# A change to a kernel

A Trainium2 kernel in raw Bass. Each change is traced through the code before it is run; then its result is given, and at the end why.

## The inputs

The reference program's inputs, by name, type and shape:

~~~text
x: float32 [16, 128, 256]
ctx_1024: float32 [16, 128, 256]
mask_1x1xSxS2_ik0: int32 [1, 1, 128, 128]
mask_BxS2_bk0: bool [16, 128]
L0_xattn_wq_w: float32 [256, 256]
L0_xattn_wq_b: float32 [256]
L0_xattn_wk_w: float32 [256, 256]
L0_xattn_wk_b: float32 [256]
L0_xattn_wv_w: float32 [256, 256]
L0_xattn_wv_b: float32 [256]
L0_xattn_out_w: float32 [256, 256]
L0_xattn_out_b: float32 [256]
L0_ffn_w_gate: float32 [8, 256]
L0_ffn_w1: float32 [8, 256, 128]
L0_ffn_w2: float32 [8, 128, 256]
L0_ffn_w3: float32 [8, 256, 128]
L0_ffn_sw1: float32 [256, 256]
L0_ffn_sw2: float32 [256, 256]
L0_ffn_sw3: float32 [256, 256]
L0_ffn_expert_bias: float32 [8]
L1_ffn_router_kernel_DE: float32 [256, 8]
L1_ffn_kernel_gating_EDF: float32 [8, 256, 512]
L1_ffn_kernel_up_EDF: float32 [8, 256, 512]
L1_ffn_kernel_down_EFD: float32 [8, 512, 256]
L2_xattn_Wq: float32 [256, 256]
L2_xattn_bq: float32 [256]
L2_xattn_Wk: float32 [256, 256]
L2_xattn_bk: float32 [256]
L2_xattn_Wv: float32 [256, 256]
L2_xattn_bv: float32 [256]
L2_xattn_Wo: float32 [256, 256]
L2_xattn_bo: float32 [256]
L2_ffn_kernel: float32 [256, 256]
L2_ffn_bias: float32 [256]
L2_ffn_a: float32 [256, 16]
L2_ffn_b: float32 [16, 256]
L3_xattn_Wk1: float32 [256, 256]
L3_xattn_Wq1: float32 [256, 256]
L3_xattn_Wv1: float32 [256, 256]
L3_xattn_Wk2: float32 [256, 256]
L3_xattn_Wq2: float32 [256, 256]
L3_xattn_Wv2: float32 [256, 256]
L3_xattn_W1: float32 [256, 256]
L3_xattn_b1: float32 [256]
L3_xattn_W2: float32 [256, 256]
L3_xattn_b2: float32 [256]
L3_xattn_gamma: float32 [256]
L3_xattn_beta: float32 [256]
L3_ffn_gate_w: float32 [8, 256]
L3_ffn_w1: float32 [8, 1024, 256]
L3_ffn_w2: float32 [8, 256, 1024]
L3_ffn_w3: float32 [8, 1024, 256]
~~~

## The kernel

This version passes the check below. Parts that the changes do not touch are left out, as marked.

~~~python
from contextlib import ExitStack
import concourse.bass as bass
from concourse import mybir
P = 128
TILES = 16
T = 4
GROUPS = TILES // T
STREAMS = 2
TS = T // STREAMS
FIRST = TILES - T
D = 256
KC = D // P
H = 16
HD = D // H
E = 8
# ... lines 16 to 19 left out
MOE_TILES = 2 * NTOK // SLOT + E - 1
SPARE = E * REGION
HID0 = 128
# ... lines 23 to 25 left out
HIDS = {1: 512, 3: 1024}
# ... lines 27 to 35 left out
AX = mybir.AxisListType.X
RMAX = bass.bass_isa.ReduceOp.max
ds = bass.ds
# ... lines 39 to 45 left out
class BankPlan:
    def __init__(self):
        self.done = [0] * 8
        self.ring = 0
        self.acc = 0
# ... lines 51 to 68 left out
        plan = {key: (b, base, per[b], k) for key, (b, base, k) in table.items()}
# ... lines 70 to 72 left out
def job(plan, key, turn):
    b, base, per, k = plan[key]
    return b, turn * per + (base + k + 1)
class Waits:
    def __init__(self, engine):
        self.engine = engine
        self.plan = None
    def at_least(self, sem, plan, key, turn, more):
        b, n = job(plan, key, turn)
        _, base, _, k = plan[key]
        if self.plan is not plan:
            self.plan, self.had = plan, {}
        if self.had.get(b, -1) < base + k + more:
            self.had[b] = base + k + more
# ... lines 87 to 93 stand in the diff
    pre = bp.phase([("wab", 0), ("wab", 1), ("bo",)], 1)
    k1 = [("cT", 0), ("cT", 1), ("kT", 0), ("kT", 1)] + [("v", t) for t in range(T)]
    k1 += [("xT0", 0), ("xT0", 1), ("qT", 0), ("qT", 1)]
# ... lines 97 to 122 left out
    at, mid = k1.index(("xT1", 0)), k1.index(("up", 2))
# ... lines 124 to 128 left out
    jr = bp.phase([("ow",)] + [("gu", t) for t in range(T)] + [("hs",)], GROUPS)
# ... lines 130 to 174 left out
    at = k3.index(("xT7", 0))
# ... lines 176 to 179 left out
    with ctx:
        def sb(name, shape, dt=F32):
            return ctx.enter_context(nc.sbuf_tensor(name, shape, dt))
        sems = {}
        def sem(name):
            if name not in sems:
                sems[name] = ctx.enter_context(nc.semaphore(name))
            return sems[name]
        bank = [ctx.enter_context(nc.psum_tensor(f"bank{b}", [P, 512], F32)) for b in range(8)]
        bank_full = [sem(f"bank_full{b}") for b in range(8)]
        bank_empty = [sem(f"bank_empty{b}") for b in range(8)]
        xs_dram = nc.dram_tensor("expert_rows_in", ((SPARE + 1) * SLOT, D), F32, kind="Internal").ap()
        ys_dram = nc.dram_tensor("expert_rows_out", ((SPARE + 1) * SLOT, D), F32, kind="Internal").ap()
        X = sb("x_stream", [P, TILES * D])
# ... lines 194 to 203 left out
        causal16 = sb("causal16", [P, H, H])
# ... lines 205 to 218 left out
        BIG = sb("work", [P, 12288])
        KB, SB = 3, 4
        kEO = BIG[:, 0:2048].rearrange("p (c a n) -> p c a n", c=KC, a=2)
        SBIAS = BIG[:, 2048:3072].bitcast(BF16).rearrange("p (r c a k) -> p r c a k", r=4, c=KC, a=2)
        SC = BIG[:, 3072:3072 + 1024 * SB].rearrange("p (b h k) -> p b h k", b=SB, h=8)
        PT = BIG[:, 7168:7168 + 1024 * KB].rearrange("p (b h q) -> p b h q", b=KB, h=8)
        ZERO = sb("zero", [P, D])
# ... lines 226 to 231 stand in the diff
        CKM = sb("k_bias_by_parity", [P, KC, 2])
        LGA = sb("router0_logits", [P, TILES * E])
        cT = sb("ctx_cols", [P, KC, T * P])
# ... lines 235 to 242 left out
        SPAN = sb("span", [P, H, P])
        PRD = [PRDA[:, :], SPAN[:, 8:16, :].rearrange("p h k -> p (h k)")]
        NQ = SPAN[:, 0:8, :].rearrange("p h k -> p (h k)").rearrange("p (t n) -> p t n", t=T)
        EXTRA = sb("extra", [P, 3072])
# ... lines 247 to 252 left out
        MX16 = sb("row_max16", [P, T * H])
        RC16 = sb("row_rec16", [P, T * H])
# ... lines 255 to 257 left out
        SRC = sb("source_row", [P, TILES * 2 * E])
        WV = sb("choice_weight", [P, TILES * 2])
# ... lines 260 to 293 left out
        OHS = BIG[:, 2176:2688].rearrange("p (a n) -> p a n", a=2 * T)
        OWS = BIG[:, 2688:3200].rearrange("p (t n) -> p t n", t=T)
        OWT = BIG[:, 3200:3712].rearrange("p (t n) -> p t n", t=T)
        GT = BIG[:, 3712:4224]
        SGR = BIG[:, 4224:5248].rearrange("p (t k n) -> p t k n", t=T, k=2)
        HR = BIG[:, 5248:6272].rearrange("p (a n) -> p a n", a=2 * T)
        HS = BIG[:, 6272:6336]
        EO = BIG[:, 6336:6592]
# ... lines 302 to 327 left out
        def per_tile(ps, n=D):
# ... lines 329 to 339 left out
        xg = lambda g, t: X[:, ds((T * g + t) * D, D)]
        xgroup = lambda g: X[:, ds(g * T * D, T * D)].rearrange("p (t n) -> p t n", t=T)
        def bc(ap, n):
            return ap.unsqueeze(len(ap.shape)).to_broadcast(list(ap.shape) + [n])
        def rep(ap, n, at=1):
            s = list(ap.shape)
            return ap.unsqueeze(at).to_broadcast(s[:at] + [n] + s[at:])
# ... lines 347 to 358 left out
        def score_products(tt, dst, t, k):
            nk = PAIRBLK[k]
            q = NQ[:, t, :].rearrange("p (h d) -> p h d", h=H)
            kv = CG2[:, t, :].rearrange("p (k d) -> p k d", k=H)
# ... lines 363 to 369 stand in the diff
        def _(sp):
            def load_x(g, name):
                sp.dma_start(xgroup(g), x_in[ds(g * T, T), :, :].rearrange("t p n -> p t n")).then_inc(sem(name), 16)
            load_x(0, "x0_loaded")
            for dst, src in consts:
                sp.dma_start(dst, src).then_inc(sem("const_loaded"), 16)
# ... lines 376 to 382 stand in the diff
                load_x(g, "x_loaded")
            sp.wait_ge(sem("zero_set"), 1)
            for i in range(zrows.shape[0]):
                sp.dma_start(zrows[i, :, :].rearrange("p (r d) -> p r d", d=D), rep(ZERO[:, :], ZCHUNK)).then_inc(sem("lists_zeroed"), 16)
            def ctx_loads():
                b, n = job(j1, ("cT", 1), 0)
                sp.wait_ge(bank_full[b], n + 1)
                sp.dma_start(CG[:, :, :], ctx_in[T:2 * T, :, :].rearrange("t p n -> p t n")).then_inc(sem("ctx_loaded"), 16)
                with sp.Fori(1, GROUPS - 1) as g:
# ... lines 392 to 404 stand in the diff
                    sp.dma_start(yrows[i, :, :].rearrange("p (r d) -> p r d", d=D), rep(ZERO[:, :], ZCHUNK)).then_inc(sem("results_zeroed"), 16)
            def experts(layer):
                wsrc = ins[f"moe{layer}"]
# ... lines 408 to 410 left out
                def load_up(u, j):
                    e = sp.value_load(tile_e[0:1, ds(j, 1)], min_val=0, max_val=E - 1)
                    sp.dma_start(WB[u][:, 0:split], wsrc[ds(e, 1), :, 0:split].rearrange("a p n -> p (a n)")).then_inc(sem(f"up_loaded{u}"), 16)
                def load_down(u, j):
                    e = sp.value_load(tile_e[0:1, ds(j, 1)], min_val=0, max_val=E - 1)
                    sp.dma_start(WB[u][:, split:width], wsrc[ds(e, 1), :, split:width].rearrange("a p n -> p (a n)")).then_inc(sem(f"down_loaded{u}"), 16)
                def load_rows(u, j):
                    r = sp.value_load(tile_r[0:1, ds(j, 1)], min_val=0, max_val=SPARE)
                    sp.dma_start(XS[:, u, :], xs_dram[ds(r * SLOT, SLOT), :]).then_inc(sem(f"rows_loaded{u}"), 16)
# ... lines 420 to 423 left out
                def store(plan, turn, u, j, i):
# ... lines 425 to 431 left out
                    sp.dma_start(ys_dram[ds(r * SLOT, SLOT), :], YS[:, u, :]).then_inc(sem(f"y_stored{u}"), 16)
                first, start, loop, end = (moe[layer][kind][1] for kind in ("first", "start", "loop", "end"))
# ... lines 434 to 453 left out
                sp.wait_ge(sem("rows_sent"), 16 * 2 * TILES * (1 if layer == 1 else 2))
# ... lines 455 to 460 left out
                if layer == 1:
                    sp.sem_inc(sem("norm_rows_free"), 1)
                    for dst, src in w3loads:
                        sp.dma_start(dst, src).then_inc(sem("w3_loaded"), 16)
                    sp.dma_start(CG[:, :, :], ctx_in[0:T, :, :].rearrange("t p n -> p t n")).then_inc(sem("ctx_loaded"), 16)
# ... lines 466 to 477 left out
            sp.dma_start(CG[:, :, :], ctx_in[T:2 * T, :, :].rearrange("t p n -> p t n")).then_inc(sem("ctx_loaded"), 16)
            with sp.Fori(0, GROUPS - 2) as i:
                b, n = job(j3, ("cT", 1), i)
                sp.wait_ge(bank_full[b], n + 1)
                sp.dma_start(CG[:, :, :], ctx_in[ds((i + 2) * T, T), :, :].rearrange("t p n -> p t n")).then_inc(sem("ctx_loaded"), 16)
# ... lines 483 to 488 left out
            with sp.Fori(0, GROUPS) as g:
                sp.wait_ge(sem("x_final"), PRIMED + g + 1)
                sp.dma_start(out[ds(g * T, T), :, :].rearrange("t p n -> p t n"), xgroup(g)).then_inc(sem("out_stored"), 16)
            sp.wait_ge(sem("out_stored"), 16 * GROUPS)
        @block.tensor
        def _(pe):
# ... lines 495 to 508 left out
            def cols(plan, g, name, w, src):
                for m in range(KC):
                    ps, b = fill(plan, g, (name, m))
                    for c in range(KC):
                        last = mm(ps[:, :], w[:, c, m * P:(m + 1) * P], src[:, c, :], c == 0, c == KC - 1)
                    last.then_inc(bank_full[b], 1)
# ... lines 515 to 534 left out
            def list_ranks(plan, g, turn):
# ... lines 536 to 538 left out
                    for s in range(t + 1):
                        mm(ps[:, t * E:(t + 1) * E], tri[:, :] if s == t else ones[:, :], SEL[:, s, :], s == 0, s == t)
                for s in range(T):
# ... lines 542 to 548 stand in the diff
                logits(plan, turn, "lg1", Wr[1], kT)
            def phase1(plan, turn, g, prev):
                pe.wait_ge(sem("ctx_loaded"), 16 * (g + 1))
# ... lines 552 to 556 left out
                pe.wait_ge(sem("normed"), 2 * g + 1)
# ... lines 558 to 564 left out
                for a, i in att_order:
                    t, j, u, w = i // 2, i % 2, i % KB, i % SB
                    if a == "s":
# ... lines 568 to 570 left out
                        for m in range(KC):
                            for x in range(2):
                                rows = slice(32 * (2 * j + x), 32 * (2 * j + x) + 32)
# ... lines 574 to 610 left out
                pe.wait_ge(sem("normed"), 2 * g + 2)
# ... lines 612 to 638 left out
            def routed_start():
                pe.wait_ge(sem("choices_counted"), 1)
                ps, b = fill(jr0, 0, ("cnt",))
                mm(ps[:, 0:E], ones[:, :], SEL[:, 0, :]).then_inc(bank_full[b], 1)
                pe.wait_ge(sem("first_rows_spread"), 2)
                ps, b = fill(jr0, 0, ("gt",))
                for e in range(E):
                    for c in range(KC):
                        last = mm(ps[:, 0:256], XE[:, c, P * e:P * e + P], W13[:, c, 256 * e:256 * e + 256],
                                  e == 0 and c == 0, e == E - 1 and c == KC - 1)
                last.then_inc(bank_full[b], 1)
                ready(jr0, 0, ("gt",))
            def routed(g):
                pe.wait_ge(sem("pairs_built"), g + 1)
                ps, b = fill(jr, g, ("ow",))
                for t in range(T):
                    last = pe.transpose(ps[:, t * P:(t + 1) * P], OWS[:, t, :], ident[:, :])
                last.then_inc(bank_full[b], 1)
                ready(jr, g, ("ow",))
                for t in range(T):
                    ps, b = fill(jr, g, ("gu", t))
                    mm(ps[:, :], OWT[:, t, :], GT).then_inc(bank_full[b], 1)
                ps, b = fill(jr, g, ("hs",))
                for t in range(T):
                    ready(jr, g, ("gu", t))
                    for k in range(2):
                        last = mm(ps[:, 0:64], HR[:, 2 * t + k, :], OHS[:, 2 * t + k, :], t == 0 and k == 0, t == T - 1 and k == 1)
                last.then_inc(bank_full[b], 1)
            def routed_end():
                ready(jr, GROUPS - 1, ("hs",))
                ps, b = fill(jr1, 0, ("dn",))
                for e in range(E):
                    last = mm(ps[0:E, 0:D], HS[:, E * e:E * e + E], W2[:, e, :], e == 0, e == E - 1)
                last.then_inc(bank_full[b], 1)
# ... lines 673 to 721 left out
            def phase3(plan, turn, g, following, front_only=False):
# ... lines 723 to 854 left out
            def all_experts(layer):
                first, start, loop = (moe[layer][kind][1] for kind in ("first", "start", "loop"))
# ... lines 857 to 870 left out
        def _(act):
            fulls = Waits(act)
            def full(plan, g, key):
                b = fulls.at_least(bank_full, plan, key, g, 1)
                return bank[b], b
            def copy_cols(plan, g, name, dst, bias=None):
                for m in range(KC):
                    ps, b = full(plan, g, (name, m))
                    if bias is None:
                        act.activation(dst[:, m, :], ps[:, :], ACT.Copy).then_inc(bank_empty[b], 1)
                    else:
                        act.activation(dst[:, m, :], ps[:, :], ACT.Identity, bias=col_bias[:, bias, m:m + 1]).then_inc(bank_empty[b], 1)
            def phase1(plan, turn, g, prev):
# ... lines 884 to 889 left out
                for t in range(T):
                    ps, b = full(plan, turn, ("v", t))
                    act.activation(V0[:, t, :, 0:HD], ps[:, 0:D].rearrange("p (h d) -> p h d", h=H), ACT.Copy).then_inc(bank_empty[b], 1)
                copy_cols(plan, turn, "xT0", xT)
                copy_cols(plan, turn, "qT", qT, CQ0)
                for n in range(UNITS + 4):
# ... lines 896 to 898 left out
                    if n < UNITS:
                        u = n % SB
                        act.wait_ge(sem("maxima"), UNITS * g + (n + 1))
                        for x in range(2):
                            ps, b = full(plan, turn, ("s", n, x))
                            for h in range(4 * x, 4 * x + 4):
                                last = act.activation(SC[:, u, h, :], ps[:, (h % 4) * P:(h % 4 + 1) * P], ACT.Exp, bias=MX[:, 32 + 8 * u + h:33 + 8 * u + h])
                            last.then_inc(bank_empty[b], 1)
                    if 2 <= n < UNITS + 2:
                        i = n - 2
                        for x in range(2):
# ... lines 910 to 916 stand in the diff
                copy_cols(plan, turn, "xT1", xT)
                if prev is not None:
                    router_exps(prev)
# ... lines 920 to 930 left out
                act.activation(LGA[:, ds(g * T * E, T * E)], ps[:, 0:T * E], ACT.Copy).then_inc(bank_empty[b], 1)
            def router0_exp():
                act.wait_ge(sem("router0_in"), 1)
                act.activation(R0(0), R0(0), ACT.Exp).then_inc(sem("logits_exp"), 1)
            def routed(g):
                ps, b = full(jr, g, ("ow",))
                act.activation(OWT, ps[:, :].rearrange("p (t n) -> p t n", t=T), ACT.Copy).then_inc(bank_empty[b], 1)
# ... lines 938 to 946 stand in the diff
                act.wait_ge(sem("router_in"), 2 * turn + 2)
                act.activation(small[:, 8, 0:T], small[:, 8, 0:T], ACT.Exp).then_inc(sem("router_exp"), 1)
# ... lines 949 to 961 left out
            def phase3(plan, turn, g, following, front_only=False):
                def copy(name, u, dst):
                    ps, b = full(plan, turn, (name, u))
                    act.activation(dst, per_chunk(ps), ACT.Copy).then_inc(bank_empty[b], 1)
# ... lines 966 to 970 left out
                def exps(i, u):
                    act.wait_ge(sem(f"shifted_s{u}"), 3 * g + (i + 1))
                    act.activation(tiles(SC2, u), tiles(SC2, u), ACT.Exp).then_inc(sem(f"probs_s{u}"), 1)
# ... lines 974 to 1018 left out
            act.wait_ge(sem("const_loaded"), 16 * len(consts))
            phase1(j1, 0, 0, None)
# ... lines 1021 to 1029 stand in the diff
                experts(layer, 0, "start", 0)
                with act.Fori(0, LOOPS - 1) as n:
                    experts(layer, n + 1, "loop", n)
                experts(layer, LOOPS, "end", 0)
# ... lines 1034 to 1040 left out
        def _(dve):
            step = [0, 0, 0]
            turn_of = [0]
            def d(ins):
                ins.then_inc(sem("dve_step"), 1)
                step[2] += 1
                return ins
            def settle(but=0):
                dve.wait_ge(sem("dve_step"), turn_of[0] * step[1] + (step[0] + step[2] - but))
            def alone():
                dve.sem_inc(sem("dve_passed"), 1)
            def enter(turn, per):
                turn_of[0], step[1], step[2] = turn, per, 0
            def leave(turns):
                assert step[2] == step[1], f"steps of a turn: {step[2]}"
                step[0] += step[1] * turns
                turn_of[0], step[1], step[2] = 0, 0, 0
            fulls, empties = Waits(dve), Waits(dve)
            def full(plan, g, key):
                b = fulls.at_least(bank_full, plan, key, g, 1)
                return bank[b], b
            def evacuated(plan, g, key):
                empties.at_least(bank_empty, plan, key, g, 1)
            def tt(o, a, b, op):
                return dve.tensor_tensor(o, a, b, op)
            def norm_stats(src, eps, which=range(T), stream=""):
                lo, hi = which[0], which[-1] + 1
                for t in which:
                    d(dve.bn_stats(ST[:, t, :], src(t)))
                settle()
                alone()
                for t in which:
                    d(dve.bn_aggr(MV[:, t, :], ST[:, t, :]))
                settle()
                dve.tensor_scalar(VE[:, lo:hi], MV[:, lo:hi, 1], eps, None, ALU.add).then_inc(sem("variance" + stream), 1)
            def norm_apply(src, dst, count, last=None, which=range(T), stream=""):
                dve.wait_ge(sem("rstd" + stream), count)
                for t in which:
                    i = dve.tensor_scalar(dst(t), src(t), MV[:, t, 0:1], RS[:, t:t + 1], ALU.subtract, ALU.mult)
                    if t < which[-1] or last is None:
                        d(i)
                    else:
                        i.then_inc(sem(last + stream), 1)
# ... lines 1084 to 1091 left out
            def rank(v, n, lower, o, T=T, cmpa=cmpa, cmpb=cmpb):
# ... lines 1093 to 1101 left out
                settle()
                d(dve.tensor_reduce(o, gt, AX, ALU.add))
                settle()
# ... lines 1105 to 1123 stand in the diff
                        at = 32 + 8 * (i % SB) + 4 * x
                        last = dve.tensor_reduce(MX[:, at:at + 4], ps[:, :].rearrange("p (h k) -> p h k", h=4), AX, ALU.max, negate=True)
                    last.then_inc(sem("maxima"), 1)
                def norm_out(t):
# ... lines 1128 to 1132 left out
                    tt(AO[:, t, :].rearrange("p (h d) -> p h d", h=H), o[:, :, 0:HD], bc(r, HD), ALU.mult).then_inc(bank_empty[b], 1)
# ... lines 1134 to 1149 left out
                for t in range(T):
                    ps, b = full(plan, turn, ("xo", t))
                    tt(xg(g, t), xg(g, t), ps[:, 0:D], ALU.add).then_inc(bank_empty[b], 1)
# ... lines 1153 to 1160 left out
                def add_y(t):
                    ps, b = full(plan, turn, ("acc", "y", t))
                    tt(xg(g, t), xg(g, t), ps[:, 0:D], ALU.add).then_inc(bank_empty[b], 1)
# ... lines 1164 to 1176 left out
            def router0():
# ... lines 1178 to 1182 left out
                tt(R0(0), l, bc(MX[:, 0:TILES], E), ALU.subtract).then_inc(sem("router0_in"), 1)
# ... lines 1184 to 1202 left out
                src = SRC[:, :].rearrange("p (t k e) -> p t k e", t=TILES, k=2)
                for k in range(2):
                    d(dve.tensor_scalar(src[:, :, k, :], R0(8), float(k), None, ALU.is_equal))
                settle()
                chosen = R0CMP[0][:, 0:2 * TILES * E].rearrange("p (t k e) -> p t k e", t=TILES, k=2)
                d(tt(chosen, src, rep(R0(1), 2, 2), ALU.mult))
# ... lines 1209 to 1215 stand in the diff
                d(dve.memset(HS, 0.0))
                d(dve.memset(GT, 0.0))
                d(dve.tensor_reduce(small[:, 0, 0:E], SRC[:, :].rearrange("p (a e) -> p e a", e=E), AX, ALU.add))
                settle()
                dve.tensor_copy(SEL[:, 0, :], small[:, 0, 0:E]).then_inc(sem("choices_counted"), 1)
                for half in range(2):
# ... lines 1222 to 1227 stand in the diff
                count, begin, end = small[:, 1, 0:E], small[:, 2, 0:E], small[:, 3, 0:E]
                before = cmpa[:, 0:E * E].rearrange("p (i j) -> p i j", i=E)
                d(tt(before, lower8[:, :, :], rep(count, E), ALU.mult))
                settle()
                d(dve.tensor_reduce(begin, before, AX, ALU.add))
                settle()
                d(tt(end, begin, count, ALU.add))
                place = bc(FLAT[:, :], E)
                d(tt(flat3(EO), place, rep(begin, 2 * TILES), ALU.is_ge))
                settle()
# ... lines 1238 to 1262 stand in the diff
                evacuated(jr1, 0, ("dn",))
            def score_sum(t, k, part):
                return dve.tensor_reduce(S16[:, t, 4 * k:4 * k + 4, 0:PAIRBLK[k]], part.rearrange("p (h k d) -> p h k d", h=4, d=HD), AX, ALU.add)
# ... lines 1266 to 1276 stand in the diff
                    def multiply(k):
                        settle(1 if k < 2 else 0)
                        d(product(tt, part(k), t, k))
                    def reduce(k, but):
                        settle(but)
                        d(total(t, k, part(k)))
                    for step in (lambda: multiply(0), lambda: multiply(1), lambda: reduce(0, 1), lambda: multiply(2),
# ... lines 1284 to 1331 stand in the diff
            def lists(plan, plan_turn, g, turn, of_probs):
                evacuated(plan, plan_turn, ("lg1",))
                d(dve.tensor_reduce(MX[:, 0:T], sm(2), AX, ALU.max))
                settle()
                tt(sm(1), sm(2), bc(MX[:, 0:T], E), ALU.subtract).then_inc(sem("router_in"), 1)
# ... lines 1337 to 1355 left out
                tt(small[:, 8, 0:T], two[:, :, 1], two[:, :, 0], ALU.subtract).then_inc(sem("router_in"), 1)
# ... lines 1357 to 1419 left out
            def experts(layer, i, kind, turn):
                steps, plan = moe[layer][kind]
                h = HIDS[layer] // P // 2
                first = 0 if layer == 1 else MOE_TILES * (HIDS[1] // P // 2)
                n = 0
                for s in steps:
                    if s[0] == "xsT":
                        rows_out(plan, turn, s[1])
                    elif s[0] == "up":
                        _, u, c = s
                        n += 1
                        ps, b = full(plan, turn, s)
                        dve.wait_ge(sem("silu_slots"), i * (2 * h) + (first + n))
# ... lines 1433 to 1450 left out
            def phase3(plan, turn, g, following, front_only=False):
# ... lines 1452 to 1455 left out
                def shift(u):
# ... lines 1457 to 1459 left out
                    tt(sc, sc, bc(MX[:, TS * u:TS * (u + 1)], P), ALU.subtract).then_inc(sem(f"shifted_s{u}"), 1)
# ... lines 1461 to 1466 left out
                def weighted(u, name, dst):
                    ps, b = full(plan, turn, (name, u))
                    tt(tiles(dst, u), per_tile(ps), bc(RC[:, TS * u:TS * (u + 1)], D), ALU.mult).then_inc(bank_empty[b], 1)
# ... lines 1470 to 1483 left out
                def values_out():
                    for u in streams:
                        ps, b = full(plan, turn, ("v2", u))
                        tt(tiles(V2, u), per_tile(ps), rep(row_bias[:, BV2, :], TS), ALU.add).then_inc(bank_empty[b], 1)
# ... lines 1488 to 1495 left out
                for u in streams:
# ... lines 1497 to 1499 left out
                    dve.scalar_tensor_tensor(half, ps[:, 0:TS * P], float(D) ** -0.5, km, ALU.mult, ALU.mult).then_inc(bank_empty[b], 1)
# ... lines 1501 to 1517 left out
                for u in streams:
                    ps, b = full(plan, turn, ("s3", u))
                    dve.scalar_tensor_tensor(tiles(SC2, u), per_tile(ps, P), float(P) ** -0.5, rep(causal[:, :], TS), ALU.mult, ALU.add).then_inc(bank_empty[b], 1)
# ... lines 1521 to 1532 left out
                for u in streams:
                    ps, b = full(plan, turn, ("s4", u))
                    dve.tensor_scalar(tiles(SC2, u), per_tile(ps, P), float(P) ** -0.5, None, ALU.mult).then_inc(bank_empty[b], 1)
# ... lines 1536 to 1539 left out
                for u in streams:
# ... lines 1541 to 1549 left out
                    tt(tiles(N2, u), tiles(N2, u), rep(row_bias[:, BET, :], TS), ALU.add).then_inc(sem(f"normed_s{u}"), 1)
                for u in streams:
                    ps, b = full(plan, turn, ("h", u))
                    tt(cols_of(hTt, u), per_chunk(ps), bc(col_bias[:, CB1, :], TS * P), ALU.add).then_inc(bank_empty[b], 1)
# ... lines 1554 to 1626 left out
            def straight(body):
                step[1] = 0
                body()
                step[0], step[2] = step[0] + step[2], 0
            straight(lambda: phase1(j1, 0, 0, None))
            with dve.Fori(0, GROUPS - 1) as n:
# ... lines 1633 to 1651 stand in the diff
            straight(quantized_weight)
            straight(lambda: phase3(j3f, 0, 0, None, True))
            with dve.Fori(0, GROUPS - 1) as g:
                enter(g, STEPS["phase3"])
                phase3(j3, g, g, g + 1)
# ... lines 1657 to 1674 left out
        def _(pool):
            def alone():
                pool.sem_inc(sem("pool_passed"), 1)
            def power(count, stream=""):
                pool.wait_ge(sem("variance" + stream), count)
                pool.tensor_tensor(RS[:, :], VE[:, :], neg_half[:, :], ALU.pow).then_inc(sem("rstd" + stream), 1)
            def powers(count):
                for u in range(STREAMS):
                    part = slice(u * TS, (u + 1) * TS)
                    pool.wait_ge(sem(f"variance_s{u}"), count)
                    pool.tensor_tensor(RS[:, part], VE[:, part], neg_half[:, part], ALU.pow).then_inc(sem(f"rstd_s{u}"), 1)
            def x_bias(g):
                pool.wait_ge(sem("normed"), 2 * g + 1)
                alone()
                xx = xgroup(g)
                pool.tensor_tensor(xx, xx, rep(row_bias[:, BO0, :], T), ALU.add).then_inc(sem("x_biased"), 1)
            def x_bias_streams(g, normed, which):
                for u in range(STREAMS):
                    pool.wait_ge(sem(f"normed_s{u}"), normed)
                    alone()
                    xx = xstream(g, u).rearrange("p (t n) -> p t n", t=TS)
                    pool.tensor_tensor(xx, xx, rep(row_bias[:, which, :], TS), ALU.add).then_inc(sem(f"x_biased_s{u}"), 1)
            def scatter(turn, rows):
                pool.wait_ge(sem("slots_found"), turn + 1)
                alone()
                for t in range(T):
                    for k in range(2):
                        pool.indirect_dma_start(out=xs_dram, out_offset=bass.IndirectOffsetOnAxis(ap=IDXG[:, 2 * t + k:2 * t + k + 1], axis=0),
                                                in_=rows[:, t, :], in_offset=None).then_inc(sem("rows_sent"), 16)
            def gather(g, turn, u=0):
                pool.tensor_copy(IDXP[:, u, :], IDX[:, ds(g * 2 * T, 2 * T)]).then_inc(sem("gather_index"), 1)
                pool.wait_ge(sem("gather_index"), turn + 1)
                alone()
                for t in range(T):
                    for k in range(2):
                        pool.indirect_dma_start(out=YA[u][:, 2 * t + k, :], out_offset=None, in_=ys_dram,
                                                in_offset=bass.IndirectOffsetOnAxis(ap=IDXP[:, u, 2 * t + k:2 * t + k + 1], axis=0)).then_inc(sem(f"rows_gathered{u}"), 16)
            def phase1(plan, turn, g, prev, sent=None):
                power(2 * g + 1)
                if prev is not None:
                    power(2 * prev + 1, "_l1")
                    if sent is not None:
                        scatter(sent, NA)
                x_bias(g)
                if prev is not None:
# ... lines 1720 to 1727 stand in the diff
                    powers(7 * g + 1)
                    x_bias_streams(g, 5 * g + 1, BO2)
# ... lines 1730 to 1739 left out
                for u in range(STREAMS):
                    n1 = tiles(N1, u)
                    pool.wait_ge(sem(f"n1_raw_s{u}"), g + 1)
                    pool.tensor_tensor(n1, n1, rep(row_bias[:, GAM, :], TS), ALU.mult).then_inc(sem("n1_scaled"), 1)
                    pool.wait_ge(sem("n1_scaled"), 2 * g + (u + 1))
                    pool.tensor_tensor(n1, n1, rep(row_bias[:, BET, :], TS), ALU.add).then_inc(sem(f"n1_ready_s{u}"), 1)
                powers(7 * g + 5)
                for u in range(STREAMS):
                    pool.wait_ge(sem(f"normed_s{u}"), 5 * g + 4)
                    pool.tensor_tensor(tiles(N2B, u), tiles(N2, u), rep(row_bias[:, BB2, :], TS), ALU.add).then_inc(sem(f"n2_biased_s{u}"), 1)
# ... lines 1750 to 1756 left out
            def k(ins):
                ins.then_inc(c, 1)
# ... lines 1759 to 1800 left out
            pool.affine_select(out=head_of[:, :], in_=head_of[:, :], pattern=[[HD, 8]], compare_op=ALU.is_ge, fill=0.0,
                               base=HD - 1, channel_multiplier=-1).then_inc(sem("masks_built"), 1)
# ... lines 1803 to 1827 left out
def kernel(**inputs):
    import numpy as np
    import concourse.bacc as bacc
    from concourse.bass_utils import run_bass_kernel_spmd
    A = {k: np.asarray(v) for k, v in inputs.items()}
    kc = lambda w: np.ascontiguousarray(w.reshape(w.shape[0] // P, P, w.shape[1]).transpose(1, 0, 2))
# ... lines 1834 to 1839 stand in the diff
        "lora_a": A["L2_ffn_a"].T, "lora_b": A["L2_ffn_b"], "kernel": kc(A["L2_ffn_kernel"]),
        "row_bias": np.concatenate([A[L0 + "wv_b"], A[L0 + "out_b"], A[L2 + "bv"], A[L2 + "bo"], A["L2_ffn_bias"],
                                    A[L3 + "gamma"], A[L3 + "beta"], A[L3 + "b2"]]),
        "col_bias": np.stack([A[n].reshape(KC, P) for n in (L0 + "wq_b", L0 + "wk_b", L2 + "bq", L2 + "bk", L3 + "b1", L0 + "wv_b")]).transpose(2, 0, 1),
# ... lines 1844 to 1856 left out
    def experts(gate, up, down):
        hid = gate.shape[2]
        gu = np.concatenate([gate, up], axis=2).reshape(E, KC, P, 2 * hid).transpose(0, 2, 1, 3).reshape(E, P, -1)
        dn = down.reshape(E, hid // P, P, D).transpose(0, 2, 1, 3).reshape(E, P, -1)
        return np.concatenate([gu, dn], axis=2)
# ... lines 1862 to 1866 left out
    ins = {n: nc.dram_tensor(f"in_{n}", a.shape, mybir.dt.from_np(a.dtype), kind="ExternalInput").ap() for n, a in arrays.items()}
# ... lines 1868 to 1871 left out
~~~

## The check

Each version is built for the chip and then run in the instruction-level simulator with its race detector on. The run must end, and the outputs must be finite and agree with the reference within bounds. A version can fail by a data race, a semaphore race, a deadlock, NaN or inf, wrong values, a read of memory that it has not written, or a refusal by the build. The simulator fills memory that was never written with NaN and refuses most reads of bytes that still belong to an earlier tile.

## Change 1, to the kernel above

~~~diff
--- before.py
+++ after.py
@@ -87,7 +87,9 @@
             self.engine.wait_ge(sem[b], n + more)
         return b
 L1_FRONT, L1_STEP, L1_SHIFT = 10, 4, 5
-STEPS = {"phase1": 141, "routed": 1, "layer1": 96, "phase3": 133, "last": 16}
+LATE = range(1, T)
+LAST_SHIFT = 1
+STEPS = {"phase1": 142,  "layer1": 96, "phase3": 133, "last": 16}
 def build(nc, ins, out):
     x_in, ctx_in, mask_qk, mask_bk = ins["x"], ins["ctx"], ins["mask_qk"], ins["mask_bk"]
     bp = BankPlan()
@@ -226,6 +228,7 @@
         NBG = sb("key_penalty", [P, T * P])
         CG = sb("ctx_rows", [P, T, D])
         CG2 = sb("ctx_rows_layer1", [P, T, D])
+        CG2D = sb("ctx_rows_by_dim", [P, T, D])
         NA = sb("norm_rows_layer1", [P, T, D])
         PRDA = sb("products_dve", [P, 4 * H * HD])
         PAR = sb("head_parity", [P, 2])
@@ -363,7 +366,7 @@
             return tt(dst.rearrange("p (h k d) -> p h k d", h=4, d=HD), rep(q[:, 4 * k:4 * k + 4, :], nk, 2), rep(kv[:, 0:nk, :], 4), ALU.mult)
         def value_products(tt, dst, t, k):
             nk = PAIRBLK[k]
-            vt = CG2[:, t, :].rearrange("p (k d) -> p d k", k=H)
+            vt = CG2D[:, t, :].rearrange("p (d k) -> p d k", k=H)
             return tt(dst.rearrange("p (h d k) -> p h d k", h=4, d=HD), rep(S16b[:, t, 4 * k:4 * k + 4, 0:nk], HD, 2), rep(vt[:, :, 0:nk], 4), ALU.mult)
         block = ctx.enter_context(nc.Block())
         @block.sync
@@ -376,7 +379,10 @@
             sp.dma_start(CG[:, :, :], ctx_in[0:T, :, :].rearrange("t p n -> p t n")).then_inc(sem("ctx_loaded"), 16)
             for dst, src in w1loads[:len(W0)]:
                 sp.dma_start(dst, src).then_inc(sem("w0_loaded"), 16)
-            sp.dma_start(CG2[:, :, :], ctx_in[0:T, :, :].rearrange("t p n -> p t n")).then_inc(sem("ctx2_loaded"), 16)
+            def load_ctx2(at):
+                for dst, src in ((CG2, ctx_in), (CG2D, ins["ctx_by_dim"])):
+                    sp.dma_start(dst[:, :, :], src[at, :, :].rearrange("t p n -> p t n")).then_inc(sem("ctx2_loaded"), 16)
+            load_ctx2(slice(0, T))
             for dst, src in w1loads[len(W0):]:
                 sp.dma_start(dst, src).then_inc(sem("w1_loaded"), 16)
             for g in range(1, GROUPS):
@@ -392,13 +398,13 @@
                     b, n = job(jf, ("cT", 1), g)
                     sp.wait_ge(bank_full[b], n)
                     sp.dma_start(CG[:, :, :], ctx_in[ds((g + 1) * T, T), :, :].rearrange("t p n -> p t n")).then_inc(sem("ctx_loaded"), 16)
-                    sp.wait_ge(sem("normed_l1"), 2 * g)
-                    sp.dma_start(CG2[:, :, :], ctx_in[ds(g * T, T), :, :].rearrange("t p n -> p t n")).then_inc(sem("ctx2_loaded"), 16)
+                    sp.wait_ge(sem("normed_l1"), g)
+                    load_ctx2(ds(g * T, T))
                     sp.wait_ge(sem("rows_sent"), 16 * 2 * T * g)
                     sp.sem_inc(sem("norm_rows_free"), 1)
                 last = GROUPS - 1
-                sp.wait_ge(sem("normed_l1"), 2 * last)
-                sp.dma_start(CG2[:, :, :], ctx_in[last * T:GROUPS * T, :, :].rearrange("t p n -> p t n")).then_inc(sem("ctx2_loaded"), 16)
+                sp.wait_ge(sem("normed_l1"), last)
+                load_ctx2(slice(last * T, GROUPS * T))
                 sp.wait_ge(sem("rows_sent"), 16 * 2 * T * last)
                 sp.sem_inc(sem("norm_rows_free"), 1)
                 for i in range(yrows.shape[0]):
@@ -542,7 +548,7 @@
                     last = mm(ps[:, T * E:(T + 1) * E], ones[:, :], SEL[:, s, :], s == 0, s == T - 1)
                 last.then_inc(bank_full[b], 1)
             def layer1_logits(plan, turn, g):
-                pe.wait_ge(sem("normed_l1"), 2 * g + 2)
+                pe.wait_ge(sem("normed_l1"), g + 1)
                 turn_rows(plan, turn, "xT3", NA)
                 ready(plan, turn, ("xT3", 0))
                 ready(plan, turn, ("xT3", 1))
@@ -910,7 +916,7 @@
                             ps, b = full(plan, turn, ("p", i, x))
                             act.activation(PT[:, i % KB, 4 * x:4 * x + 4, :], ps[:, :].rearrange("p (h k) -> p h k", h=4), ACT.Copy).then_inc(bank_empty[b], 1)
                     if n == L1_SHIFT and prev is not None:
-                        exps16(prev)
+                        exps16(prev + 1)
                 copy_cols(plan, turn, "aT", aT)
                 if prev is not None:
                     copy_cols(plan, turn, "xT3", kT)
@@ -938,9 +944,10 @@
                 for t in range(T):
                     ps, b = full(jr, g, ("gu", t))
                     act.activation(SGR[:, t, :, :], ps[:, :].rearrange("p (k n) -> p k n", k=2)[:, :, 0:HID0], ACT.Silu).then_inc(sem("routed_silu"), 1)
-            def exps16(g):
-                act.wait_ge(sem("shifted16"), g + 1)
-                act.activation(EXTRA[:, 1024:2048], EXTRA[:, 1024:2048], ACT.Exp).then_inc(sem("probs16"), 1)
+            def exps16(count, part=range(T)):
+                rows = EXTRA[:, 1024 + 256 * part[0]:1024 + 256 * (part[-1] + 1)]
+                act.wait_ge(sem("shifted16"), count)
+                act.activation(rows, rows, ACT.Exp).then_inc(sem("probs16"), 1)
             def router_exps(turn):
                 act.wait_ge(sem("router_in"), 2 * turn + 1)
                 act.activation(small[:, 1, :], small[:, 1, :], ACT.Exp).then_inc(sem("router_exp"), 1)
@@ -1021,9 +1028,11 @@
             with act.Fori(0, GROUPS - 1) as n:
                 phase1(jf, n, n + 1, n)
             router0_exp()
-            with act.Fori(0, GROUPS) as g:
+            for g in range(GROUPS):
                 routed(g)
-            exps16(GROUPS - 1)
+                if g == LAST_SHIFT:
+                    exps16(GROUPS, LATE)
+            exps16(GROUPS + 1, range(1))
             copy_cols(j2, 0, "xT3", kT)
             router_exps(GROUPS - 1)
             def all_experts(layer):
@@ -1105,19 +1114,8 @@
             sm = lambda i, n=E: small[:, i, 0:T * n].rearrange("p (t e) -> p t e", t=T)
             def phase1(plan, turn, g, prev):
                 norm(lambda t: xg(g, t), lambda t: XN[:, t, :], 1e-5, 2 * g + 1, "normed")
-                pieces = [] if prev is None else layer1_pieces(prev)
-                marks = {p: n + 1 for n, p in enumerate(pieces) if isinstance(p, str)}
-                def some(count):
-                    for _ in range(count):
-                        while pieces and isinstance(pieces[0], str):
-                            pieces.pop(0)
-                        if pieces:
-                            pieces.pop(0)()
-                def until(mark):
-                    while mark in pieces:
-                        p = pieces.pop(0)
-                        if not isinstance(p, str):
-                            p()
+                left = Pieces([] if prev is None else layer1_pieces(prev, 2 * prev + 1, prev + 1) + layer1_rows_out(prev, 2 * prev + 2))
+                some, until = left.some, left.until
                 def maxima(i):
                     for x in range(2):
                         ps, b = full(plan, turn, ("s", i, x))
@@ -1209,7 +1207,7 @@
                 settle()
                 d(dve.tensor_reduce(WV[:, :].rearrange("p (t k) -> p t k", t=TILES), chosen, AX, ALU.add))
                 settle()
-            def routed_start():
+            def routed_start(some):
                 flat3 = lambda ap: ap.rearrange("p (a e) -> p a e", e=E)
                 router0()
                 d(dve.memset(XE, 0.0))
@@ -1222,6 +1220,7 @@
                     i = dve.tensor_copy(XE.rearrange("p c (e n) -> p c e n", n=DIAG)[:, :, :, E * E * half:E * E * half + E],
                                         rep(xT[:, :, 0:E], E, 2))
                     i.then_inc(sem("first_rows_spread"), 1)
+                some(2)
                 ps, b = full(jr0, 0, ("cnt",))
                 dve.tensor_copy(small[:, 1, 0:E], ps[:, 0:E]).then_inc(bank_empty[b], 1)
                 evacuated(jr0, 0, ("cnt",))
@@ -1238,25 +1237,27 @@
                 d(tt(flat3(cmpb[:, :]), place, rep(end, 2 * TILES), ALU.is_lt))
                 settle()
                 d(tt(EO, EO, cmpb[:, :], ALU.mult))
+                some(4)
                 ps, b = full(jr0, 0, ("gt",))
                 d(dve.tensor_copy(GT[0:64, 0:256], ps[0:64, 0:256]))
                 dve.tensor_copy(GT[64:P, 256:512], ps[64:P, 0:256]).then_inc(bank_empty[b], 1)
                 settle()
-            def routed(g):
-                eo = EO[:, ds(g * 2 * T * E, 2 * T * E)].rearrange("p (a e) -> p a e", e=E)
-                src = SRC[:, ds(g * 2 * T * E, 2 * T * E)].rearrange("p (a e) -> p a e", e=E)
+            def routed_pairs(g):
+                at = slice(g * 2 * T * E, (g + 1) * 2 * T * E)
+                eo = EO[:, at].rearrange("p (a e) -> p a e", e=E)
+                src = SRC[:, at].rearrange("p (a e) -> p a e", e=E)
                 d(tt(OHS.rearrange("p a (e s) -> p a e s", e=E), bc(eo, E), rep(src, E, 2), ALU.mult))
                 settle()
-                tt(OWS.rearrange("p t (k n) -> p (t k) n", k=2), OHS, bc(WV[:, ds(g * 2 * T, 2 * T)], E * E), ALU.mult).then_inc(sem("pairs_built"), 1)
-                for t in range(T):
-                    ps, b = full(jr, g, ("gu", t))
-                    dve.wait_ge(sem("routed_silu"), T * g + (t + 1))
-                    tt(HR[:, 2 * t:2 * t + 2, :], ps[:, :].rearrange("p (k n) -> p k n", k=2)[:, :, HID0:2 * HID0],
-                       SGR[:, t, :, :], ALU.mult).then_inc(bank_empty[b], 1)
+                tt(OWS.rearrange("p t (k n) -> p (t k) n", k=2), OHS, bc(WV[:, g * 2 * T:(g + 1) * 2 * T], E * E), ALU.mult).then_inc(sem("pairs_built"), 1)
+            def routed_gate(g, t):
+                ps, b = full(jr, g, ("gu", t))
+                dve.wait_ge(sem("routed_silu"), T * g + (t + 1))
+                tt(HR[:, 2 * t:2 * t + 2, :], ps[:, :].rearrange("p (k n) -> p k n", k=2)[:, :, HID0:2 * HID0],
+                   SGR[:, t, :, :], ALU.mult).then_inc(bank_empty[b], 1)
+            def routed_sum(g):
                 ps, b = full(jr, g, ("hs",))
                 tt(HS, HS, ps[:, 0:64], ALU.add).then_inc(bank_empty[b], 1)
                 evacuated(jr, g, ("hs",))
-                alone()
             def routed_end():
                 ps, b = full(jr1, 0, ("dn",))
                 tt(X[0:E, FIRST * D:(FIRST + 1) * D], X[0:E, FIRST * D:(FIRST + 1) * D], ps[0:E, 0:D], ALU.add).then_inc(bank_empty[b], 1)
@@ -1266,11 +1267,14 @@
             def value_sum(t, k, part):
                 return dve.tensor_reduce(O16[:, t, 64 * k:64 * k + 64].rearrange("p (h d) -> p h d", h=4),
                                          part.rearrange("p (h d k) -> p h d k", h=4, d=HD), AX, ALU.add)
-            def layer1_pieces(g):
+            def layer1_pieces(g, powers, shifts, part=range(T)):
                 rows_t = lambda t: xg(g, t)
-                prob = EXTRA[:, 1024:2048].rearrange("p (a k) -> p a k", k=H)
-                o = EXTRA[:, 2048:3072].rearrange("p (a d) -> p a d", d=HD)
-                x = X[:, ds(g * T * D, T * D)]
+                n, lo = len(part), part[0]
+                cols = lambda at: EXTRA[:, at + 256 * lo:at + 256 * (lo + n)]
+                prob = cols(1024).rearrange("p (a k) -> p a k", k=H)
+                o = cols(2048).rearrange("p (a d) -> p a d", d=HD)
+                x = X[:, ds((g * T + lo) * D, n * D)]
+                head = slice(H * lo, H * (lo + n))
                 pieces = []
                 def own(t, product, total):
                     part = lambda k: PRD[k % 2][:, 0:4 * PAIRBLK[k] * HD]
@@ -1284,48 +1288,64 @@
                                  lambda: reduce(1, 1), lambda: multiply(3), lambda: reduce(2, 1), lambda: reduce(3, 1)):
                         pieces.append(step)
                 def query_stats():
-                    norm_stats(rows_t, 1e-5, stream="_l1")
+                    norm_stats(rows_t, 1e-5, part, "_l1")
                 def query():
-                    norm_apply(rows_t, lambda t: NQ[:, t, :], 2 * g + 1, "normed", stream="_l1")
-                    dve.wait_ge(sem("ctx2_loaded"), 16 * (g + 1))
-                    dve.wait_ge(sem("normed_l1"), 2 * g + 1)
+                    norm_apply(rows_t, lambda t: NQ[:, t, :], powers, None, part, "_l1")
+                    dve.wait_ge(sem("ctx2_loaded"), 32 * (g + 1))
+                    settle()
                 def scale():
                     settle()
-                    sv, sbv = EXTRA[:, 0:1024].rearrange("p (t n) -> p t n", t=T), EXTRA[:, 1024:2048].rearrange("p (t n) -> p t n", t=T)
-                    d(dve.scalar_tensor_tensor(sbv, sv, float(HD) ** -0.5, rep(causal16[:, :, :].rearrange("p h k -> p (h k)"), T), ALU.mult, ALU.add))
+                    sv, sbv = (cols(at).rearrange("p (t n) -> p t n", t=n) for at in (0, 1024))
+                    d(dve.scalar_tensor_tensor(sbv, sv, float(HD) ** -0.5, rep(causal16[:, :, :].rearrange("p h k -> p (h k)"), n), ALU.mult, ALU.add))
                 def largest():
                     settle()
-                    d(dve.tensor_reduce(MX16[:, :], prob, AX, ALU.max))
+                    d(dve.tensor_reduce(MX16[:, head], prob, AX, ALU.max))
                 def shift():
                     settle()
-                    tt(prob, prob, bc(MX16[:, :], H), ALU.subtract).then_inc(sem("shifted16"), 1)
+                    tt(prob, prob, bc(MX16[:, head], H), ALU.subtract).then_inc(sem("shifted16"), 1)
                 def total():
-                    dve.wait_ge(sem("probs16"), g + 1)
-                    d(dve.tensor_reduce(MX16[:, :], prob, AX, ALU.add))
+                    dve.wait_ge(sem("probs16"), shifts)
+                    d(dve.tensor_reduce(MX16[:, head], prob, AX, ALU.add))
                 def inverse():
                     settle()
-                    d(dve.reciprocal(RC16[:, :], MX16[:, :]))
+                    d(dve.reciprocal(RC16[:, head], MX16[:, head]))
                 def divide():
                     settle()
-                    d(tt(o, o, bc(RC16[:, :], HD), ALU.mult))
+                    d(tt(o, o, bc(RC16[:, head], HD), ALU.mult))
                 def add():
                     settle()
-                    d(tt(x, x, EXTRA[:, 2048:3072], ALU.add))
+                    d(tt(x, x, cols(2048), ALU.add))
+                pieces += [query_stats, query]
+                for t in part:
+                    own(t, score_products, score_sum)
+                pieces += [scale, largest, shift, "shifted", total, inverse]
+                for t in part:
+                    own(t, value_products, value_sum)
+                pieces += [divide, add]
+                return pieces
+            def layer1_rows_out(g, powers):
                 def out_stats():
                     settle()
                     alone()
-                    norm_stats(rows_t, 1e-5, stream="_l1")
+                    norm_stats(lambda t: xg(g, t), 1e-5, stream="_l1")
                 def out_rows():
                     dve.wait_ge(sem("norm_rows_free"), g + PRIMED)
-                    norm_apply(rows_t, lambda t: NA[:, t, :], 2 * g + 2, "normed", stream="_l1")
-                pieces += [query_stats, query]
-                for t in range(T):
-                    own(t, score_products, score_sum)
-                pieces += [scale, largest, shift, "shifted", total, inverse]
-                for t in range(T):
-                    own(t, value_products, value_sum)
-                pieces += [divide, add, out_stats, out_rows, "end"]
-                return pieces
+                    norm_apply(lambda t: xg(g, t), lambda t: NA[:, t, :], powers, "normed", stream="_l1")
+                return [out_stats, out_rows, "end"]
+            class Pieces:
+                def __init__(self, pieces):
+                    self.left = list(pieces)
+                def some(self, count):
+                    for _ in range(count):
+                        while self.left and isinstance(self.left[0], str):
+                            self.left.pop(0)
+                        if self.left:
+                            self.left.pop(0)()
+                def until(self, mark):
+                    while mark in self.left:
+                        p = self.left.pop(0)
+                        if not isinstance(p, str):
+                            p()
             def logits_out(plan, turn):
                 ps, b = full(plan, turn, ("lg1",))
                 dve.tensor_copy(sm(2), ps[:, 0:T * E].rearrange("p (t e) -> p t e", t=T)).then_inc(bank_empty[b], 1)
@@ -1633,19 +1653,28 @@
                 enter(n, STEPS["phase1"])
                 phase1(jf, n, n + 1, n)
             leave(GROUPS - 1)
-            straight(routed_start)
-            with dve.Fori(0, GROUPS) as g:
-                enter(g, STEPS["routed"])
-                routed(g)
-            leave(GROUPS)
-            routed_end()
-            def last_layer1():
-                for piece in layer1_pieces(GROUPS - 1):
-                    if not isinstance(piece, str):
-                        piece()
+            def last_rows():
+                last = GROUPS - 1
+                late = Pieces(layer1_pieces(last, 2 * last + 1, GROUPS, LATE))
+                routed_start(late.some)
+                for g in range(GROUPS):
+                    routed_pairs(g)
+                    late.some(5)
+                    for t in range(T):
+                        routed_gate(g, t)
+                        late.some(1)
+                    if g == LAST_SHIFT:
+                        late.until("shifted")
+                    late.some(2)
+                    routed_sum(g)
+                late.some(5)
+                routed_end()
+                late.some(len(late.left))
+                first = Pieces(layer1_pieces(last, 2 * last + 2, GROUPS + 1, range(1)) + layer1_rows_out(last, 2 * last + 3))
+                first.until("end")
                 logits_out(j2, 0)
                 lists(j2, 0, GROUPS - 1, GROUPS - 1, True)
-            straight(last_layer1)
+            straight(last_rows)
             straight(plan_tiles)
             all_experts(1)
             dve.wait_ge(sem("w3_loaded"), 16 * len(w3loads))
@@ -1720,8 +1749,8 @@
                     power(2 * prev + 2, "_l1")
                 power(2 * g + 2)
             def layer1(g):
-                power(2 * g + 1, "_l1")
-                power(2 * g + 2, "_l1")
+                for n in range(3):
+                    power(2 * g + (n + 1), "_l1")
                 scatter(g, NA)
             def phase3(plan, turn, g, following, front_only=False):
                 def front(g):
@@ -1834,6 +1863,7 @@
     L0, L1, L2, L3 = "L0_xattn_", "L1_ffn_", "L2_xattn_", "L3_xattn_"
     arrays = {
         "x": np.roll(A["x"], -T, axis=0), "ctx": np.roll(A["ctx_1024"], -T, axis=0), "mask_qk": A["mask_1x1xSxS2_ik0"].reshape(P, P),
+        "ctx_by_dim": np.roll(A["ctx_1024"], -T, axis=0).reshape(TILES, P, H, HD).transpose(0, 1, 3, 2).reshape(TILES, P, D),
         "mask_bk": np.roll(A["mask_BxS2_bk0"], -T, axis=0).reshape(-1),
         "ebias": A["L0_ffn_expert_bias"],
         "wr0": kc(A["L0_ffn_w_gate"].T), "wr1": kc(A["L1_ffn_router_kernel_DE"]), "wr3": kc(A["L3_ffn_gate_w"].T),
~~~

### Trace

1. The hunks, in order.
- Constants: `LATE` = tiles 1..3, `LAST_SHIFT` = 1, `STEPS["phase1"]` 141 → 142.
- New SBUF tensor `CG2D` [128, 4, 256] fp32, read by `value_products`.
- SP: `load_ctx2` issues two DMAs on `ctx2_loaded`; its `normed_l1` waits go from 2g to g.
- PE: `layer1_logits` waits for `normed_l1` ≥ g+1.
- ACT: `exps16(count, part)` works on part of `EXTRA[1024:2048]`; the routed loop is unrolled, with two `exps16` calls.
- DVE: `Pieces` class; `routed` is split into three and loses `alone()`; `layer1_pieces` takes `part`; `query` ends in `settle()` with no `normed_l1` increment; `last_rows` interleaves tiles 1..3 of group 3 with the routed phase.
- Pool: `layer1` runs three `power` calls.
- Host: new input `ctx_by_dim`.

2. Layout. The old `vt[p,d,k]` = ctx[p, 16k+d]. The host reshapes to (t,p,k,d) and transposes to (t,p,d,k). `"p (d k) -> p d k"` reads the same element. `CG2D` is written by the first `load_ctx2(slice(0, T))` before any read. It adds 4096 bytes per partition; the total cannot be formed from the printed lines.

3. Step count. `norm_apply` with `last=None` sends all four instructions through `d`, where three did before. That is one more step per turn: 142 agrees. `last_rows` runs under `straight`, which counts for itself.

4. `normed_l1`. Only `out_rows` increments it now, once per group. PE waits g+1: 1, 2, 3 in the loop and 4 at the end, all reached. SP waits g before loading group g: 1, 2, then `last` = 3. Each is `out_rows` of group g−1, which follows `add`, `settle()` and the stats, so every read of `CG2` and `CG2D` is finished before the overwrite.

5. `ctx2_loaded`. Can the wait 32(g+1) be met by a mix of loads? The first pair gives 32. The second pair is issued only after `normed_l1` ≥ 1, which follows DVE's wait for 32. The waits are 32, 64, 96, 128, each the full total of everything issued so far. In `last_rows` both `query` calls wait 128, already complete for the second.

6. `variance_l1` and `rstd_l1`. Groups 0..2 give 6 each. For group 3, DVE increments variance to 7 (late stats), 8 (tile 0 stats) and 9 (`out_stats`). It waits `rstd` 7, 8, 9 (`2*last+1`, `+2`, `+3`). Pool's `layer1(3)` runs `power` 7, 8, 9. `power` reads all of `VE` and writes all of `RS`, but DVE writes `VE` again only after waiting on the previous `rstd`, and reads of `RS` are settled at the end of `query`. Where Pool calls `layer1` relative to its other waits is left out.

7. `shifted16` and `probs16`. Turns give 1, 2, 3 with `exps16(prev + 1)`. The late shift gives 4, matching `exps16(GROUPS, LATE)` on columns 1280..2048, which is `cols(1024)` for lo = 1, n = 3. The tile 0 shift gives 5, matching columns 1024..1280. `total` waits 4, then 5.

8. Piece positions. The late list holds 2 + 24 + 3 = 29 pieces up to `shift`, then the mark, 2 + 24 + 2 = 28 more. `routed_start` takes 2 + 4 = 6. Group 0 takes 5 + 4 + 2, reaching 17. Group 1 takes 5 + 4, reaching 26; `until("shifted")` runs scale, largest and shift. `some(2)` runs `total` and `inverse`. Groups 2 and 3 take 22, and `some(5)` takes the remaining 4, so the late `add` is issued before `routed_end`.

9. Is there a wait cycle? `total` waits on ACT's `exps16(4, LATE)`, which stands after `routed(1)`. That needs banks ("ow") and ("gu", t) of group 1, which DVE has already consumed by waiting `routed_silu` up to 8. ACT's wait for `shifted16` ≥ 4 is met by the shift just issued. No cycle forms there. The early `query` needs SP's last `load_ctx2`, which depends only on `normed_l1` ≥ 3 from the finished loop.

10. Data split. `FIRST` = 12 is tile 0 of group 3, the only tile `routed_end` changes. The late `add` writes X columns 13·256 to 16·256; `routed_end` writes 12·256 to 13·256. The tile 0 pieces start after `evacuated(jr1, 0, ("dn",))`. `out_stats` settles before reading all four tiles. The split gives the same values.

11. The own pipeline under interleaving. `multiply(0)` and `multiply(1)` use `settle(1)`, and each reduce uses `but` = 1, assuming the previous step belongs to the pipeline. An interleaved `d` step makes `settle(1)` wait for more of the earlier steps, never fewer. In `routed_start`, `some(4)` follows `d(tt(EO, EO, ...))`: `multiply(0)` does not wait for it and does not touch `EO`; `multiply(1)` covers it, and the final `settle()` precedes `routed_pairs`. In group 2, `multiply(0)` of the values reads `S16b` after `total` has waited on `probs16`.

12. Shared scratch. Router state lives in `small`, `cmpa`, `cmpb`, `MX`, `SEL`, `SRC`; the pieces use `ST`, `MV`, `VE`, `RS`, `NQ`, `PRD`, `EXTRA`, `MX16`, `RC16`. `OHS` to `EO` lie in `BIG[2176:6592]`; `NQ` and `PRD[1]` lie in `SPAN`. The definitions of `XE`, `W13`, `W2`, `R0`, `R0CMP`, `cmpa` and `cmpb` are left out, so an alias onto `SPAN`, `PRDA` or `EXTRA` cannot be tested. In `routed_start`, `query` writes `NQ` while PE's ("gt",) matmuls may still read `XE`; no printed line makes these overlap.

13. The removed `alone()`. It incremented `dve_passed` after `evacuated(jr, g, ("hs",))`; no printed line waits on `dve_passed`. The wait itself stays. The next `routed_pairs` overwrites `OHS` after that wait, which follows PE's ("hs",) matmuls through `bank_full`. `OWS` was read by the transposes before ("gu") was filled. `HS` of the next group is read after `evacuated`. `SGR` is rewritten by ACT after ("gu") of g+1, which follows `pairs_built` ≥ g+2, issued after the gates of g were consumed by PE.

14. `Waits` after unrolling. Its cache keys on the plan, not on the turn: `self.had.get(b, -1) < base + k + more` and `if self.plan is not plan` resets it. Inside `Fori` the body was traced once, so each wait was emitted with the register g. Now `routed(g)` on ACT and the routed functions on DVE are traced four times with the same plan object `jr`. At g = 0, ACT's `full(jr, 0, ("ow",))` records base+k+1 for that bank. At g = 1 the same key gives the same base+k+1, which is not greater, so no `wait_ge` is emitted. No other plan is used between the trips: `exps16` and the pieces never call `full`.

15. Following it. At g = 1 ACT's copy `activation(OWT, ps...)` runs with no wait on `bank_full`, right after the Silu of group 0. PE's group 1 transposes into that bank are unordered with the read. The Trainium skill, page "PSUM — Partial Sum Buffer", states that two engines on one bank and quadrant collide without arbitration. On DVE, `evacuated(jr, g, ("hs",))` and `full(jr, g, ("hs",))` are dropped for g = 1..3 as well; `routed_sum(1)` reads the bank unordered with PE's matmuls. This also corrects step 13: those waits exist only for g = 0.

16. Weighing. The dropped waits are certain on every build. ACT's early copy also increments `bank_empty`, which PE waits on, so a semaphore complaint is possible. The unordered PSUM read, and ACT's rewrite of `SGR` against DVE's gate reads of group 0, come first or alongside. Wrong values would follow later. The forecast is a data race at routed group 1.

Verdict before the run: it fails with a data race (chance of passing: 3 in 100).

### Result

The version failed with a data race.

~~~text
PsumBankConflict: PSUM bank conflict (core 0): Activation READ(bank2) and the earlier DVE READ(bank2) both use PSUM bank 2, partitions 0-31, and nothing orders them: the earlier instruction is DVE instruction #718 and engine Activation is only synchronized with DVE instructions through #712.
Prior Instruction I-5578 : DVE TensorTensor wait:S[routed_silu]>=1 out=[dt.float32@work_set+5248:[[12288, 128], [1, 256]]] in=[dt.float32@bank2_set+128:[[512, 128], [256, 2], [1, 128]], dt.float32@work_set+4224:[[12288, 128], [1, 256]]] op=AluOpType.mult  update:S[bank_empty2]++1
Current Instruction I-4179 : ACT Activation out=[dt.float32@work_set+4224:[[12288, 128], [1, 256]]] in=[dt.float32@bank2_set:[[512, 128], [256, 2], [1, 128]], 0, 1, 0] func=ActivationFunctionType.Silu  update:S[routed_silu]++1
~~~

## Trying a fix

Steps 14 and 15 found this: `had` ignores the turn, so with `jr` at g = 1 ACT's Silu into `SGR` (work_set+4224) reads bank 2 without a wait, beside DVE #718, group 0's gate. The cache must restart per turn; in `at_least` this mends both engines.

~~~diff
--- before.py
+++ after.py
@@ -81,6 +81,6 @@
         b, n = job(plan, key, turn)
         _, base, _, k = plan[key]
-        if self.plan is not plan:
-            self.plan, self.had = plan, {}
+        if self.plan is not plan or self.turn is not turn:
+            self.plan, self.turn, self.had = plan, turn, {}
         if self.had.get(b, -1) < base + k + more:
             self.had[b] = base + k + more
~~~

Each unrolled `jr` turn now emits its own `bank_full` and `bank_empty` waits. PE refills a bank only after DVE's gate released it, so ACT's next Silu follows the gate, for both bank 2 and `SGR`. Inside `Fori` the turn stays one object, and any repeated wait is already met. The risk left is a hidden second fault: scratch aliases in left-out lines, Pool's order around `layer1`, or the removed `alone()`. The printed counts agree, so a pass is likelier. Chance of passing: 82 in 100.

The patched version passed the check.

The pass confirms that waits per turn order the routed groups as the detector requires; the patched version was not run on a chip. It cures the fault, since the missing waits return, and it keeps the unrolled loops and the interleaving. It gives up no part of the change. That PE refills a bank only after DVE's release, and that every turn in a `Fori` body stays one object, rest on left-out lines and are likely.

## Why change 1 failed

The rule comes from the code. `Waits.at_least` emits a wait only if `self.had.get(b, -1) < base + k + more`, a value that omits the turn. In the earlier kernel `with act.Fori(0, GROUPS) as g` traced `routed(g)` once, with the turn in a register, so every trip ran its waits.

A chip would be harmed (not run). The Trainium skill, page "PSUM — Partial Sum Buffer", states that overlapping ScalarE and VectorE reads of one bank and quadrant collide. The Silu can also read group 0's data.

The trace in hindsight. The forecast was right, and step 14 decided it. Step 13 held several false claims. "The wait itself stays": `evacuated(jr, g, ("hs",))` is emitted only for g = 0, as step 15 corrected. The claims that rest on it, that `OHS` is overwritten and `HS` is read after that wait, therefore fail for groups 2 and 3. So does the claim that `pairs_built` ≥ g+2 is issued after PE consumed the gates of g, for g = 1 and 2. "`SGR` is rewritten by ACT after ("gu") of g+1": that wait is dropped for g = 1..3, and this Silu is the reported instruction. Step 15 led with the `OWT` copy against PE; the message names the Silu against DVE's gate, the pair that step 16 listed through `SGR`. Step 9 said that ACT's `routed(1)` needs the banks of group 1; in the failing version it waits for none of them. It also said that DVE had consumed those banks, but ACT alone reads ("ow"). The finding of no cycle stands. The piece counts (29, 28, 17, 26, 4) recount correctly. Steps 2, 6 and 12 rested on left-out lines; the patched version changes only `Waits` and passes, so those doubts raise nothing in the simulator.

To carry over. When a hardware loop is unrolled into a Python loop, check every helper that skips waits it believes already emitted: its cache must be keyed by the trip or cleared when the trip changes, or later trips can lose waits that they need.
